# A change to a kernel

A Trainium2 kernel in raw Bass. Each change is traced through the code before it is run; then its result is given, and at the end why.

## The inputs

From the reference program:

~~~python
kernel_name = 'mk_macaron_d1_jaxref_r4_83dea8'
~~~

The reference program's inputs, by name, type and shape:

~~~text
L0_attn_x: float32 [4, 512, 512]
L0_attn_qkv_w: float32 [16, 48]
L0_attn_conv_w0: float32 [8, 1, 3, 3]
L0_attn_conv_b0: float32 [8]
L0_attn_conv_w1: float32 [8, 1, 3, 3]
L0_attn_conv_b1: float32 [8]
L0_attn_proj_w: float32 [16, 16]
L0_attn_proj_b: float32 [16]
L0_attn_ln_w: float32 [16]
L0_attn_ln_b: float32 [16]
L0_ffn_w12: float32 [8, 512, 512]
L0_ffn_w3: float32 [8, 512, 256]
L0_ffn_router_w: float32 [8, 512]
L0_ffn_expert_bias: float32 [8]
L0_ffn_sw1: float32 [2048, 512]
L0_ffn_sw2: float32 [2048, 512]
L0_ffn_sw3: float32 [512, 2048]
~~~

## The kernel

This version passes the check below. Parts that the changes do not touch are left out, as marked.

~~~python
from contextlib import ExitStack
import concourse.bass as bass
from concourse import mybir
ALU = mybir.AluOpType
ACT = mybir.ActivationFunctionType
AX = mybir.AxisListType
F32 = mybir.dt.float32
BF16 = mybir.dt.bfloat16
I32 = mybir.dt.int32
P = 128
EPS = 1e-5
class Count:
    def __init__(self, sem):
        self.sem = sem
# ... lines 15 to 24 left out
    def sync(self):
        if self.value() == 0:
            return
        self.eng.wait_ge(self.c.sem, self.value())
def macaron(nc, x, wall, rwT, ebias, qkvw, projw, projb, convw, convb, lnw, lnb, out):
    ROWS, D = x.shape
    NDC = D // P
    E = rwT.shape[1]
    NU = (wall.shape[0] - 1) // 2
    WW = wall.shape[2]
    HC = 256
    KT = HC // P
    NT = ROWS // P
    IMG = 512
    TI = IMG // P
    IMAGES = ROWS // IMG
    NB = (2 * ROWS + E * (P - 1)) // P
    C = qkvw.shape[0]
    H = C // 2
    WL = 8
    NTOK = WL * WL
    PL = NTOK * H
    HALVES = 2 * IMAGES
    AP1 = NTOK * C
    SCALE = float(H) ** -0.5
    GU = 2 * NDC * HC
    W3OFF = GU
    PASSES = ((0, 0), (0, 1), (1, 0))
    UNIT = NU * KT
    UNITS = 2 * IMAGES
    SLOTS_ALL = UNITS * UNIT
    ROUTED_AT = (UNIT + 8, 7 * UNIT + 4)
    assert W3OFF + KT * D == WW and NB == 39 and UNIT == 16 and NU == E and NT == 16
    x1p = nc.dram_tensor("x1p", [ROWS, D], F32).ap()
    x1d = nc.dram_tensor("x1d", [ROWS, D], F32).ap()
    xln2 = nc.dram_tensor("xln2", [ROWS, D], F32).ap()
    attd = nc.dram_tensor("attd", [ROWS, D], F32).ap()
    x2d = nc.dram_tensor("x2d", [ROWS, D], F32).ap()
    x2p = nc.dram_tensor("x2p", [ROWS, D], F32).ap()
    xnd = nc.dram_tensor("xnd", [ROWS, D], F32).ap()
    sorted_y = nc.dram_tensor("sorted_y", [NB * P, D], F32).ap()
    xT3d = nc.dram_tensor("xT3d", [P, 2, NDC, IMG], BF16).ap()
    wsplit = nc.dram_tensor("wsplit", [NU, P, 2, WW], BF16).ap()
    ctx = ExitStack()
    with ctx:
        def sb(name, shape, dt=F32):
            return ctx.enter_context(nc.sbuf_tensor(name, shape, dt))
        banks = [ctx.enter_context(nc.psum_tensor(f"bank{i}", [P, 512], F32)) for i in range(8)]
        psG, psU, psD, psS = banks[0], banks[1], banks[2:6], banks[6:8]
        wr = sb("wr", [P, E, 2, WW], BF16)
        wb = sb("wb", [P, 2, 2, WW], BF16)
        xT = [sb(f"xT{i}", [P, 2, NDC, IMG], BF16) for i in range(2)]
        hs = sb("hs", [P, 2, 2, IMG], BF16)
        sgh = sb("sgh", [P, 2, IMG])
        rows = sb("rows", [P, 9, D])
        R_TOK, R_TMP, R_QKV = 2 * AP1, 3 * AP1, 4 * AP1
        R_SMALL = R_QKV + 2 * 6 * PL
        region = sb("region", [P, R_SMALL + 3 * NTOK])
        WIDE = 2 * AP1
        ident = sb("ident", [P, P])
        identb = sb("identb", [P, P], BF16)
        tri = sb("tri", [P, P])
        ones = sb("ones", [P, P])
        ones3 = sb("ones3", [3, P], BF16)
        rw = sb("rw", [P, NDC, E])
        eb = sb("eb", [P, E])
        iota8 = sb("iota8", [P, E])
# ... lines 92 to 109 left out
        scores = sb("scores", [P, NT, E])
# ... lines 111 to 114 left out
        def S(name):
            if name not in sems:
                sems[name] = Count(ctx.enter_context(nc.semaphore(name)))
            return sems[name]
# ... lines 119 to 128 left out
        def words(at, n, dt=F32):
            a = region[:, at:at + n]
            return a if dt == F32 else a.bitcast(dt)
        def T(q):
            return rows[:, q, :]
        def wide(at):
            return words(at, WIDE, BF16).rearrange("p (a c r) -> p a c r", a=2, c=NDC)
        smalls = rows[:, 4:9, :].rearrange("p a d -> p (a d)")
        msum_of = smalls[:, 0:NT * E].rearrange("p (t e) -> p t e", t=NT)
        ranked = smalls[:, 5 * D - 2 * P:5 * D]
        at_row = smalls[:, 0:1024].bitcast(BF16).rearrange("p (t r) -> p t r", t=NT)
        reached = smalls[:, 1024:1344].bitcast(BF16).rearrange("p (t k) -> p t k", t=NT)
        in_block = smalls[:, 1344:1656].bitcast(BF16).rearrange("p (t k) -> p t k", t=NT)
        named = smalls[:, 1664:2288].bitcast(BF16).rearrange("p (t k) -> p t k", t=NT)
        lists = smalls[:, 2288:2444].rearrange("p (h k) -> p h k", h=2)
        blocks, row = smalls[:, 2444:2460], smalls[:, 2460:2476]
        SCRATCH = wr[:, E - 1].rearrange("p a w -> p (a w)").bitcast(F32)
        projf, pbf, cbcol, mean8, bprod, brow, brest = (SCRATCH[:, a:a + n] for a, n in (
            (0, P), (P, P), (2 * P, 1), (2 * P + 8, 8), (3 * P, P), (D, 4 * P), (2 * D, 4 * P)))
        bpart = [SCRATCH[:, (3 + q) * D:(3 + q) * D + 2 * P].bitcast(BF16) for q in range(3)]
        def image_of(u):
            return u // IMAGES, u % IMAGES
        XT = [xT[0], xT[1], wide(0), wide(WIDE), xT[0], xT[1], xT[0], wide(0)]
        XT_READ = [xT[0], xT[1], xT[0], xT[1], xT[0], xT[1], xT[0], wide(0)]
        def order_of(u):
            return list(range(NU)) if u % 2 == 0 else list(range(NU - 1, -1, -1))
        def chunk(s):
            return order_of(s // UNIT)[s % UNIT // KT]
        raw = [words(R_QKV + q * WW, WW) for q in range(2)]
        SPLITS = []
        for w in range(NU):
            SPLITS += [(2 * w - 2, "gu", w), (2 * w - 1, "down", w)]
        for ex in range(E):
            at = 2 * ex + 4 if ex < E - 1 else UNIT + 3
            SPLITS += [(at, "gu", NU + ex), (at + 1, "down", NU + ex)]
        SPLITS.sort(key=lambda p: p[0])
        SPLIT_NO = {(kind, n): k for k, (_, kind, n) in enumerate(SPLITS)}
        def splits_at(s):
            return [(kind, n) for at, kind, n in SPLITS if at == s]
        def split_part(kind, n):
            cols = slice(0, GU) if kind == "gu" else slice(GU, WW)
            return (wr[:, n - NU] if n >= NU else wb[:, n % 2]), cols
        def raw_of(n):
            if NU <= n < NU + E - 2:
                return wr[:, n - NU + 1].rearrange("p a w -> p (a w)").bitcast(F32)
            return raw[n % 2]
        def raw_wait(e, kind, n):
            if n >= NU:
                e.wait_ge(S(f"expert_loaded{n - NU}").sem, 16)
            elif kind == "gu":
                e.wait_ge(S(f"raw_gu_loaded{n % 2}").sem, 16 * (n // 2 + 1))
            else:
                e.wait_ge(S(f"raw_down_loaded{n % 2}").sem, 16 * (n // 2 + 1))
        def act_split(e, kind, n):
            dst, cols = split_part(kind, n)
            raw_wait(e, kind, n)
            if kind == "gu" and 2 <= n < NU:
                e.wait_ge(S("h_u").sem, 2 * n - 2)
                e.wait_ge(S(f"split_stored{n % 2}").sem, 16 * (n // 2))
            if kind == "down" and 2 <= n < NU:
                e.wait_ge(S("h_d").sem, 4 * (2 * n - 2))
            if kind == "gu" and NU < n < NU + E - 1:
                e.wait_ge(S("w_low").sem, split_done("down", n - 1))
            if kind == "gu" and n == NU + E - 1:
                e.wait_ge(S("bias_moved").sem, 48)
            e.activation(dst[:, 0, cols], raw_of(n)[:, cols], ACT.Copy).then_inc(S("w_high").sem, 1)
        def vec_split(e, kind, n):
            dst, cols = split_part(kind, n)
            e.wait_ge(S("w_high").sem, SPLIT_NO[kind, n] + 1)
            e.tensor_tensor(dst[:, 1, cols], raw_of(n)[:, cols], dst[:, 0, cols], ALU.subtract).then_inc(S("w_low").sem, 1)
        def split_done(kind, n):
            return SPLIT_NO[kind, n] + 1
        def load_raw(e, n):
            q = n % 2
            src = wall[2 * n if n < NU else 2 * (n - NU) + 1].rearrange("p w -> p w")
            if 2 <= n < NU or n >= NU + E - 2:
                e.wait_ge(S("w_low").sem, split_done("down", n - 2 if n < NU else n - E))
            if n >= NU:
                e.dma_start(raw_of(n), src).then_inc(S(f"expert_loaded{n - NU}").sem, 16)
                return
            e.dma_start(raw[q][:, 0:GU], src[:, 0:GU]).then_inc(S(f"raw_gu_loaded{q}").sem, 16)
            e.dma_start(raw[q][:, GU:WW], src[:, GU:WW]).then_inc(S(f"raw_down_loaded{q}").sem, 16)
        def store_split(e, w):
            e.wait_ge(S("w_low").sem, split_done("down", w))
            e.dma_start(wsplit[w], wb[:, w % 2]).then_inc(S(f"split_stored{w % 2}").sem, 16)
        def raws_at(s):
            if s % 2 == 0 and 0 <= s < 2 * (NU - 2):
                return [s // 2 + 2]
            if s % 2 == 1 and 0 < s < 2 * (E - 2):
                return [NU + s // 2]
            return [NU + E - 2] if s == 2 * NU - 4 else [NU + E - 1] if s == 2 * NU - 2 else []
        def chunk_loaded(u, m):
            w = order_of(u)[m]
            return w % 2, 16 * (3 * (u - 1) + (m - 2) // 2 + 1)
        def load_gu(e, s):
            u, m = s // UNIT, s % UNIT // KT + 2
            w = order_of(u)[m]
            if u == 1:
                e.wait_ge(S(f"split_stored{w % 2}").sem, 16 * NU // 2)
            e.wait_ge(S("h_u").sem, s + 1)
            e.dma_start(wb[:, w % 2, :, 0:GU], wsplit[w, :, :, 0:GU]).then_inc(S(f"gu_loaded{w % 2}").sem, 16)
        def load_down(e, s):
            u, m = s // UNIT, s % UNIT // KT + 2
            w = order_of(u)[m]
            e.wait_ge(S("h_d").sem, 4 * (s + 1))
            e.dma_start(wb[:, w % 2, :, GU:WW], wsplit[w, :, :, GU:WW]).then_inc(S(f"down_loaded{w % 2}").sem, 16)
        def reload_after(s):
            return s >= UNIT and s % 2 == 1 and s % UNIT < UNIT - 2 * KT
        def kept(n):
            return 16 * (n // 2 + 1)
        def tile_slot(n):
            return TILE_SLOT[n]
        def row_of(n):
            t = n % NT
            return slice(t * P, (t + 1) * P)
        class Prep:
            def __init__(self, n):
                self.n, self.f, self.i, self.tt = n, n // NT, n % NT // TI, n % TI
                self.j = n - NT
                self.q = n % 2
                self.xr = T(4 + self.q) if self.f else T(n % 4)
# ... lines 250 to 286 left out
            def vec_norm(self, e):
# ... lines 288 to 292 left out
                e.tensor_scalar(self.xc, self.xr, mv[:, self.q, 0:1], rstd[:, self.q, :], ALU.subtract,
# ... lines 294 to 299 left out
            def act_rows(self, e, ps):
                if self.n:
                    e.wait_ge(S("p_lo").sem, self.n)
                if self.f and self.tt == 0 and self.i < IMAGES - 1:
                    e.wait_ge(S("h_u").sem, UNIT * (self.i + 2 + 1))
# ... lines 305 to 307 left out
            def vec_low(self, e):
                e.wait_ge(S("side_read").sem, piece("rows", self.n))
                e.tensor_tensor(self.to[:, 1, :, self.cols], self.xT32.rearrange("p (c r) -> p c r", c=NDC),
                                self.to[:, 0, :, self.cols], ALU.subtract).then_inc(S("p_lo").sem, 1)
            def pe_logits(self, e, ps):
                e.wait_ge(S("side_read").sem, piece("rows", self.n))
                for c in range(NDC):
                    m = e.matmul(ps[:, 0:E], self.xT32[:, c * P:(c + 1) * P], rw[:, c, :],
                                 start=(c == 0), stop=(c == NDC - 1))
                m.then_inc(S("side_made").sem, 1)
            def act_logits(self, e, ps):
                e.activation(scores[:, self.n % NT, :], ps[:, 0:E], ACT.Copy).then_inc(S("side_read").sem, 1)
# ... lines 320 to 329 left out
        EVACS = [(UNIT, 0, x, x1p, False), (ROUTED_AT[0], 1, x, x1p, False), (2 * UNIT, 1, x1p, x1d, True),
                 (3 * UNIT, 2, x1p, x1d, True), (4 * UNIT, 3, x1p, x1d, True), (5 * UNIT, 0, x2d, x2p, False),
                 (6 * UNIT, 1, x2d, x2p, False), (7 * UNIT, 2, x2d, x2p, False), (ROUTED_AT[1], 3, x2d, x2p, False),
                 (8 * UNIT, 3, None, out, False)]
        EV_AT = [ev[0] for ev in EVACS]
        EV_STORED = [16 * (v + 1 + sum(ev[4] for ev in EVACS[:v + 1])) for v in range(len(EVACS))]
        EV_LOAD = [at - 5 for at in EV_AT]
        EV_LOAD[1], EV_LOAD[2], EV_LOAD[8] = EV_AT[1] - 4, EV_AT[2] - 2, EV_AT[8] - 3
        LAST = len(EVACS) - 1
        class Evac:
# ... lines 340 to 375 left out
            def vec_norm(self, e):
                for tt in range(TI):
                    e.wait_ge(S("ev_rstd").sem, 4 * self.k + tt + 1)
                    e.wait_ge(S(f"ev_stored{tt}").sem, EV_STORED[self.v] - 16)
                    e.tensor_scalar(T(tt), T(tt), mv[:, 4 + tt, 0:1], rstd[:, 4 + tt, :], ALU.subtract,
# ... lines 381 to 401 left out
        class Combine:
# ... lines 403 to 459 left out
            def vec_norm(self, e):
                q = 2 + self.m % 2
                e.wait_ge(S("c_rstd").sem, self.m + 1)
                e.tensor_scalar(self.a, self.r, mv[:, q, 0:1], rstd[:, q, :], ALU.subtract,
# ... lines 464 to 472 left out
        def pe_ranks(e, f, ps):
            e.wait_ge(S("p_m").sem, f + 1)
            msum = msum_of.rearrange("p t e -> p (t e)")
            e.matmul(ps[:, 0:NT * E], tri[:], msum, start=True, stop=True)
            e.matmul(ps[:, P:P + NT * E], ones[:], msum, start=True, stop=True,
# ... lines 478 to 480 left out
        def vec_list(e, o, f, k):
# ... lines 482 to 484 left out
            e.wait_ge(S("side_made").sem, piece("list", f, 0) if k else piece("ranks", f))
# ... lines 486 to 493 left out
            then(e.tensor_tensor(in_block, reached[:, :, 0:NB], reached[:, :, 1:NB + 1], ALU.subtract))
# ... lines 495 to 509 left out
        def route(e, o, f):
            at = 0
            small = []
            for shape in ((NT, E),) * 6 + ((NT + 1, E),) + ((NT, 1),) * 6 + ((E, 1),) * 2 + ((NB, E), (NB, 1)):
                n = shape[0] * shape[1]
                a = smalls[:, NT * E + at:NT * E + at + n]
                at += n
                small.append(a.rearrange("p (a b) -> p a b", a=shape[0]) if shape[1] > 1 else a)
            assert NT * E + at <= 5 * D - 2 * P
            sel, eq, sel2, rank, oh0, oh1, tp, mx, mn, den, slotf, wsel0, wsel1, nblk, bend, cmpb, bexpf = small
            oh, wsel, msum, par = (oh0, oh1), (wsel0, wsel1), msum_of, f
            c8 = smalls[:, NT * E:2 * NT * E].rearrange("p (e t) -> p e t", e=E)
            big = [P, NT, E]
            tot = ranked[:, P:P + NT * E].rearrange("p (t e) -> p t e", t=NT)
            inside = ranked[:, 0:NT * E].rearrange("p (t e) -> p t e", t=NT)
# ... lines 525 to 572 left out
            then(e.memset(tp[:, 0, :], 0.0))
            yield
            e.wait_ge(S("side_read").sem, piece("ranks", f))
            yield
            for t in range(NT):
                then(e.tensor_tensor(tp[:, t + 1, :], tp[:, t, :], tot[:, t, :], ALU.add))
                yield
            then(e.tensor_tensor(c8, tp[:, NT, :][:, :, None].to_broadcast([P, E, NT]),
                                 edges[:, 0:NT][:, None, :].to_broadcast([P, E, NT]), ALU.is_gt))
# ... lines 582 to 586 left out
            for k in range(1, E):
                then(e.tensor_tensor(bend[:, k:k + 1], bend[:, k - 1:k], nblk[:, k:k + 1], ALU.add))
                yield
            then(e.tensor_tensor(cmpb, bidx[:][:, :, None].to_broadcast([P, NB, E]),
                                 bend[:, None, :].to_broadcast([P, NB, E]), ALU.is_ge))
# ... lines 592 to 594 left out
            then(e.tensor_scalar(bexp[:, par, :], bexpf, float(E - 1), None, ALU.min))
            yield
            then(e.tensor_tensor(nblk, bend, nblk, ALU.subtract))
# ... lines 598 to 600 left out
            then(e.tensor_tensor(rank, tp[:, 0:NT, :], inside, ALU.add))
# ... lines 602 to 622 left out
        def attention_constants(e, o):
            w4 = projf.rearrange("p (t c) -> p t c", t=8)
            full = [P, 8, C]
            def centre(dst, src, n, m):
# ... lines 627 to 630 left out
                o.sync()
                yield
                o.do(e.tensor_tensor(dst, src, m[:, :, None].to_broadcast([n, 8, C]), ALU.subtract))
                o.sync()
                yield
            e.wait_ge(S("side_read").sem, piece("bias", 0))
            o.do(e.tensor_tensor(pbf[0:1, :], pbf[0:1, :], bprod[0:1, :], ALU.add))
            o.sync()
            yield
            yield from centre(wproj[:, :, 0, :], w4, P, mean8)
            o.do(e.tensor_tensor(wproj[:, :, 1, :], wproj[:, :, 0, :], lw[:][:, None, :].to_broadcast(full), ALU.mult))
            b4 = brow.rearrange("p (g t s c) -> p g t s c", g=2, t=8, s=2)
            for g in range(2):
                yield from centre(b4[0:1, g, :, 0, :], pbf[0:1, :].rearrange("p (t c) -> p t c", t=8), 1, mean8[0:1, :])
                o.do(e.tensor_tensor(b4[0:1, g, :, 1, :], b4[0:1, g, :, 0, :],
                                     lw[0:1, :][:, None, :].to_broadcast([1, 8, C]), ALU.mult))
                o.sync()
                yield
            src = brow
            for q in range(3):
                o.do(e.tensor_copy(bpart[q][0:1, :], src[0:1, :]))
                o.sync()
                yield
                if q < 2:
                    o.do(e.tensor_tensor(brest[0:1, :], src[0:1, :], bpart[q][0:1, :], ALU.subtract))
                    o.sync()
                    yield
                    src = brest
            e.engine_nop().then_inc(S("bias_parts").sem, 1)
            yield
        HALF_MOVES = 16 * 8
        BIAS_SLOT, BIAS_STEPS = UNIT - 2, (5, 5, 4, 4)
        CONST_SLOT = 2
        LOADED, STATS, NORMED, ROWS, LOGITS = range(5)
        D_SLOT = [ROUTED_AT[0] + 5 + 35 * h // 4 for h in range(HALVES)]
        B_SLOT = D_SLOT[1:] + [D_SLOT[-1] + 8]
        NORM_SLOT = [b + 2 for b in B_SLOT[:-1]] + [B_SLOT[-1] + 2]
        OUT_AT = [((n + 1, 4), (n + 1, 5)) for n in NORM_SLOT]
        TILE = []
        for n in range(NT):
            at = n - 7 if n < 4 else n - 4
            loaded = None if n < 4 else TILE[n - 4][NORMED] + 1
            TILE.append((loaded, at, at + 1, (at + 2, 0), (at + 2, 3 if n < 4 else 4)))
        for i in range(IMAGES):
            ready = OUT_AT[2 * i + 1][1][0] + 1
            if i < IMAGES - 1:
                for k, at in enumerate((ready + 1, ready + 2, ready + 4, ready + 5)):
                    TILE.append((at - 1 if k else ready, at, at + 1, (at + 2, 0), (at + 2, 4)))
            else:
                for at in (ready + 1, ready + 2):
                    TILE.append((at, at, at, (at + 1, 1), (at + 1, 2)))
                    TILE.append((at, at, at, (at + 1, 3), (at + 1, 5)))
        START = TILE[0][STATS]
        SIGMOID_SLOT = [TILE[NT * f + NT - 1][LOGITS][0] for f in range(2)]
        ROUTE_SLOT = [s + 1 for s in SIGMOID_SLOT]
        LIST_SLOT = [s + 4 for s in ROUTE_SLOT]
        assert all(LIST_SLOT[f] + 3 < ROUTED_AT[f] for f in range(2))
        PIECES = [t[ROWS] + ("rows", n, 0) for n, t in enumerate(TILE)]
        PIECES += [t[LOGITS] + ("logits", n, 0) for n, t in enumerate(TILE)]
        PIECES += [(ROUTE_SLOT[f] + 1, 3, "ranks", f, 0) for f in range(2)]
        PIECES += [(LIST_SLOT[f] + 1 + k, 4, "list", f, k) for f in range(2) for k in range(2)]
        PIECES += [(BIAS_SLOT - 1, 5, "bias", 0, 0)]
        for h in range(HALVES):
            d, b, end = D_SLOT[h], B_SLOT[h], h == HALVES - 1
            PIECES += [(d - 2, m, "turn", h, m) for m in range(2)]
            PIECES += [(d - 2, 2 + g, "qkv", h, g) if g < 4 else (d - 1, g - 4, "qkv", h, g) for g in range(WL)]
            PIECES += [(b, 4 + m, "back", h, m) for m in range(2)]
            PIECES += [(b + 1, (0, 1, 3, 4)[k], "proj", h, k) for k in range(4)]
            PIECES += [OUT_AT[h][m] + ("out", h, m) for m in range(2)]
        PIECES.sort(key=lambda p: p[:2])
        PIECE_NO = {p[2:]: k for k, p in enumerate(PIECES)}
        def pieces_at(s, pos):
            return [(k, p[2:]) for k, p in enumerate(PIECES) if p[:2] == (s, pos)]
        def piece(kind, n, m=0):
            return PIECE_NO[kind, n, m] + 1
        def pieces_before(s):
            return sum(p[0] < s for p in PIECES)
        def lows_at(s, early):
            return [n for n, t in enumerate(TILE) if t[ROWS][0] == s and (t[ROWS][1] == 0) == early]
        WORKS = [("scores", 0, x) for x in range(4)] + [("max", 0, 0)] + [("scores", 1, x) for x in range(4)] + [
            ("max", 1, 0), ("sums", 0, 0)] + [("values", 0, x) for x in range(4)] + [("sums", 1, 0)] + [
            ("values", 1, x) for x in range(4)] + [("merge", 0, 0)]
        SHARE = {"scores": 2.5, "values": 2.6, "max": 1.5, "sums": 1.3, "merge": 2.8}
        PE_SHARE = {"rows": 0.7, "logits": 0.6, "turn": 0.7, "qkv": 0.65, "back": 0.7, "proj": 1.2, "out": 0.7}
        def spare(h, s):
            left = 7.5 - 0.8 + sum(PE_SHARE.get(p[2], 1.0) for p in PIECES if p[0] == s)
            left -= sum(2.2 * (t[STATS] == s) + 0.6 * (t[NORMED] == s) + 0.7 * (t[ROWS][0] == s) for t in TILE)
            left -= 5.5 * (s in NORM_SLOT) + 2.8 * (s in EV_AT)
            left -= sum((1.5 + 2.0 * (m < TI)) * (at == s) for m, at in enumerate(COMBINE_SLOT))
            return max(left, 0.5)
        COMBINE_SLOT = [ROUTED_AT[0] + 2 * (m // 3) + m % 3 // 2 for m in range(8)]
        COMBINE_SLOT += [2 * UNIT + 3 + 2 * (m // 3) + m % 3 // 2 for m in range(8)]
        COMBINE_SLOT += [ROUTED_AT[1] + 2 * (m // 3) + m % 3 // 2 for m in range(NT)]
        WORK_SLOT = []
        for h, (d, b) in enumerate(zip(D_SLOT, B_SLOT)):
            left = [spare(h, s) for s in range(d, b)]
            rate = sum(left) / sum(SHARE[w[0]] for w in WORKS)
            at, room, done = d, left[0], 0.0
            WORK_SLOT.append({})
            for w in WORKS:
                cost = SHARE[w[0]] * rate
                while done + cost / 2 > room and at < b - 1:
                    at += 1
                    room += left[at - d]
                done += cost
                WORK_SLOT[-1][w] = at
        EXP_SLOT = [[at["max", r, 0] + 1 for r in range(2)] for at in WORK_SLOT]
        CONV_SLOT = EXP_SLOT
        def works_at(h, s):
            return [w for w in WORKS if WORK_SLOT[h][w] == s]
        class Half:
            def __init__(self, h):
                self.h, self.b = h, h // 2
                q = h % 2
                at = R_QKV + q * 6 * PL
                self.qkv = words(at, 6 * PL)
                self.plane = [words(at + k * PL, PL) for k in range(6)]
                self.V, self.Q, self.K = ([self.plane[k] for k in pair] for pair in ((0, 5), (1, 3), (2, 4)))
                self.sco = words(q * AP1, AP1)
# ... lines 750 to 773 left out
            def sp_reload(self, e):
                e.wait_ge(S("side_made").sem, piece("qkv", min(self.h + 1, HALVES - 1), WL - 1))
# ... lines 776 to 818 left out
            def vec_work(self, e, o, kind, r, k):
# ... lines 820 to 830 left out
                elif kind == "max":
# ... lines 832 to 835 left out
                    e.tensor_tensor(s3, s3, self.inv[r][:, :, None].to_broadcast([P, NTOK, WL]),
                                    ALU.subtract).then_inc(S("t_s").sem, 1)
# ... lines 838 to 940 left out
                e.activation(dst, ps[:].rearrange("p (j g) -> p j g", j=4), ACT.Copy).then_inc(S("side_read").sem, 1)
        def preps(s, stage):
            return [Prep(n) for n in range(2 * NT) if TILE[n][stage] == s]
        def combines(s):
            return [Combine(m) for m in range(2 * NT) if COMBINE_SLOT[m] == s]
        def evac_after(s):
            return [Evac(v) for v, at in enumerate(EV_AT) if at == s and s not in ROUTED_AT]
        def evac_ln_at(s):
            return [Evac(v) for v, at in enumerate(EV_AT) if at + 1 == s and EVACS[v][4]]
        at = [R_QKV]
        def take(n, dt=F32):
            a = words(at[0], n, dt)
            at[0] += n
            assert at[0] <= R_SMALL
            return a
        RX = 3
        xs = [take(D) for _ in range(RX)]
        xsT = [take(D, BF16).rearrange("p (a n) -> p a n", a=2) for _ in range(2)]
        sg = [take(HC) for _ in range(2)]
        hf = [take(HC) for _ in range(2)]
        hb = [take(HC, BF16).rearrange("p (a n) -> p a n", a=2) for _ in range(2)]
        hT = [take(HC, BF16).rearrange("p (a k n) -> p a k n", a=2, k=KT) for _ in range(2)]
        yo = [take(D) for _ in range(2)]
        psH, psX, psHT, psY = banks[0:2], banks[6], banks[7][:].bitcast(BF16)[:, 0:2 * HC], banks[4:6]
        with nc.Block() as blk:
            @blk.sync
            def _(e):
                for n in range(4):
                    Prep(n).sp_load(e)
                load_raw(e, 0)
                load_raw(e, 1)
                def slot(s):
                    for p in preps(s, LOADED):
                        p.sp_load(e)
                    for v in range(LAST):
                        if s == EV_LOAD[v]:
                            Evac(v).sp_load(e)
                    for ev in evac_after(s):
                        ev.sp_store(e)
                    for ev in evac_ln_at(s):
                        ev.sp_store_ln(e)
                    for c in combines(s):
                        c.sp_store(e)
                    for c in combines(s + 1):
                        if c.m % NT >= WAYS:
                            c.sp_load(e)
                    for p in preps(s, NORMED):
                        p.sp_store(e)
                    if s == UNIT:
                        e.wait_ge(S("p_lo").sem, NT)
                        e.wait_ge(S("h_u").sem, UNIT)
                        e.dma_start(xT[0][:], wide(0)).then_inc(S("x_moved").sem, 16)
                        e.dma_start(xT3d, wide(WIDE)).then_inc(S("x3_kept").sem, 16)
                    if s == 2 * UNIT + 1:
                        e.wait_ge(S("x3_kept").sem, 16)
                        e.wait_ge(S("h_u").sem, 2 * UNIT)
                        e.dma_start(xT[1][:], xT3d).then_inc(S("x_moved").sem, 16)
                    if 0 <= s < UNIT and s % 2 == 0:
                        store_split(e, s // 2)
                    for n in raws_at(s):
                        load_raw(e, n)
                    for h in range(HALVES):
                        if s == D_SLOT[h] - (3 if h < 1 else 4):
                            Half(h).sp_load(e)
                        if s == B_SLOT[h]:
                            Half(h).sp_reload(e)
                        if s == OUT_AT[h][1][0]:
                            Half(h).sp_store(e)
                def routed(f):
                    Evac(8 if f else 1).sp_store(e)
                    for k in range(NB):
                        e.wait_ge(S("r_yo").sem, NB * f + k + 1)
                        e.dma_start(sorted_y[k * P:(k + 1) * P, :], yo[k % 2]).then_inc(S(f"y_stored{k % 2}").sem, 16)
                    for m in range(WAYS):
                        Combine(NT * f + m).sp_load(e)
                for s in range(START, SLOTS_ALL):
                    if s in ROUTED_AT:
                        routed(ROUTED_AT.index(s))
                    slot(s)
                Evac(LAST).sp_store(e)
                evacuated(e, LAST)
                combined(e, KEPT)
            @blk.tensor
            def _(e):
                expert = {}
                e.wait_ge(S("router_loaded").sem, 16)
                e.wait_ge(S("ident_ready").sem, 1)
                def products(ps, s, gu, name, between):
                    w, k, xt = chunk(s), s % 2, XT_READ[s // UNIT]
                    i = 0
                    for c in range(NDC):
                        if c == NDC // 2:
                            sides(s, between)
                        for wp, xp in PASSES:
                            at = gu * NDC * HC + c * HC + k * P
                            m = e.matmul(ps[:], wb[:, w % 2, wp, at:at + P], xt[:, xp, c, :],
                                         start=(i == 0), stop=(i == 3 * NDC - 1))
                            i += 1
                    m.then_inc(S(name).sem, 1)
                def down(s, tt):
                    w, k = chunk(s), s % 2
                    first, last = s == 0 or s in EV_AT, s + 1 in EV_AT
                    if first and s:
                        e.wait_ge(S("ev").sem, 4 * EV_AT.index(s) + tt + 1)
                    if s in ROUTED_AT and tt >= 2:
                        e.wait_ge(S("r_yo").sem, NB * (ROUTED_AT.index(s) + 1))
                    for i, (wp, hp) in enumerate(PASSES):
                        at = W3OFF + k * D
                        m = e.matmul(psD[tt][:], hs[:, s % 2, hp, tt * P:(tt + 1) * P], wb[:, w % 2, wp, at:at + D],
                                     start=(first and i == 0), stop=(last and i == 2))
                    m.then_inc(S("h_d").sem, 1)
                def down_ready(s):
                    e.wait_ge(S("h_lo").sem, s + 1)
                    if s % 2 == 0:
                        if s < UNIT:
                            e.wait_ge(S("w_low").sem, split_done("down", chunk(s)))
                        elif s % UNIT >= 2 * KT:
                            q, v = chunk_loaded(s // UNIT, s % UNIT // KT)
                            e.wait_ge(S(f"down_loaded{q}").sem, v)
                def sides(s, pos):
                    for k, (kind, n, m) in pieces_at(s, pos):
# ... lines 1062 to 1068 left out
                        elif kind == "ranks":
# ... lines 1070 to 1084 left out
                def slot(s):
                    u = s // UNIT
# ... lines 1087 to 1090 left out
                    if s % UNIT == 0:
# ... lines 1092 to 1094 left out
                    if s % 2 == 0:
                        if s < UNIT:
                            e.wait_ge(S("w_low").sem, split_done("gu", chunk(s)))
                        elif s % UNIT >= 2 * KT:
                            q, v = chunk_loaded(u, s % UNIT // KT)
                            e.wait_ge(S(f"gu_loaded{q}").sem, v)
                    if s in ROUTED_AT:
                        e.wait_ge(S("r_mul").sem, NB * (ROUTED_AT.index(s) + 1))
# ... lines 1103 to 1110 left out
                    behind = s > 0 and s not in ROUTED_AT
# ... lines 1112 to 1124 left out
                def routed(f):
                    def rows_T(k):
# ... lines 1127 to 1130 left out
                        for c in range(NDC):
                            m = e.transpose(psX[:, c * P:(c + 1) * P], xs[q][:, c * P:(c + 1) * P], ident[:])
# ... lines 1133 to 1135 left out
                    def up(k, between):
                        expert[k] = e.value_load(bexp[0:1, f, k:k + 1], min_val=0, max_val=E - 1)
# ... lines 1138 to 1141 left out
                        for c in range(NDC):
                            if c == NDC // 2:
                                between()
                            for wp, xp in PASSES:
                                m = e.matmul(psH[k % 2][:], xsT[k % 2][:, xp, c * P:(c + 1) * P],
# ... lines 1147 to 1174 left out
                    e.wait_ge(S("side_read").sem, pieces_before(ROUTED_AT[f]))
                    e.wait_ge(S("h_mul").sem, ROUTED_AT[f])
# ... lines 1177 to 1186 left out
                for s in range(START, SLOTS_ALL):
                    if s in ROUTED_AT:
                        flush(s - 1)
                        routed(ROUTED_AT.index(s))
# ... lines 1191 to 1193 left out
            def _(e):
# ... lines 1195 to 1214 left out
                def sides(s, pos):
                    for k, (kind, n, m) in pieces_at(s, pos):
# ... lines 1217 to 1222 left out
                        elif kind == "ranks":
# ... lines 1224 to 1238 left out
                def slot(s):
                    sides(s, 0)
                    if s >= 0:
                        if s >= 2:
                            e.wait_ge(S("h_lo").sem, s - 1)
                        e.wait_ge(S("h_g").sem, s + 1)
                        e.activation(sgh[:, s % 2, :], psG[:], ACT.Silu).then_inc(S("h_silu").sem, 1)
# ... lines 1246 to 1250 left out
                    if s >= 0:
# ... lines 1252 to 1254 left out
                        e.activation(hs[:, s % 2, 0, :], sgh[:, s % 2, :], ACT.Copy).then_inc(S("h_hi").sem, 1)
# ... lines 1256 to 1259 left out
                    const_load(s - CONST_SLOT)
                    if s == BIAS_SLOT + len(BIAS_STEPS):
                        bias_move(e)
                    sides(s, 4)
                    for h in range(HALVES):
                        if s == NORM_SLOT[h]:
# ... lines 1266 to 1274 left out
                def routed(f):
                    def rows_hi(k):
# ... lines 1277 to 1279 left out
                        e.activation(xsT[k % 2][:, 0, :], psX[:], ACT.Copy).then_inc(S("r_hi").sem, 1)
# ... lines 1281 to 1302 left out
                for s in range(START, SLOTS_ALL):
                    if s in ROUTED_AT:
                        routed(ROUTED_AT.index(s))
                    slot(s)
            @blk.gpsimd
            def _(e):
                o = Own(e, own["pool"])
                o.do(e.memset(ones[:], 1.0))
                o.sync()
                o.do(e.affine_select(out=ident[:], in_=ones[:], pattern=[[-1, P]], compare_op=ALU.is_equal,
                                     fill=0.0, base=0, channel_multiplier=1))
                o.do(e.memset(nhalf[:], -0.5))
                o.sync()
                e.engine_nop().then_inc(S("ident_ready").sem, 1)
                def other_constants():
                    o.do(e.tensor_copy(identb[:], ident[:]))
                    o.do(e.memset(wqkv[:], 0.0))
                    o.do(e.memset(projf, 0.0))
                    o.do(e.memset(ones3[:], 1.0))
                    o.do(e.iota(iota8[:], pattern=[[1, E]], base=-E, channel_multiplier=0, allow_small_or_imprecise_dtypes=True))
                    o.do(e.iota(edges[:], pattern=[[P, NB + 1]], base=0, channel_multiplier=0, allow_small_or_imprecise_dtypes=True))
                    o.do(e.iota(below[:], pattern=[[1, P]], base=-P, channel_multiplier=0, allow_small_or_imprecise_dtypes=True))
                    o.do(e.iota(lane[:], pattern=[[0, 1]], base=0, channel_multiplier=1, allow_small_or_imprecise_dtypes=True))
                    o.do(e.iota(tile_no[:], pattern=[[1, NT]], base=0, channel_multiplier=0, allow_small_or_imprecise_dtypes=True))
                    o.do(e.iota(bidx[:], pattern=[[1, NB]], base=0, channel_multiplier=0, allow_small_or_imprecise_dtypes=True))
                    o.do(e.affine_select(out=tri[:], in_=ones[:], pattern=[[1, P]], compare_op=ALU.is_gt,
                                         fill=0.0, base=0, channel_multiplier=-1))
                    o.sync()
                    e.engine_nop().then_inc(c_zero.sem, 1)
                def gather_rows(f, k):
                    if k == 0:
                        e.wait_ge(S("idx_ready").sem, f + 1)
                        e.wait_ge(S("w_low").sem, len(SPLITS))
                    if k >= RX:
                        e.wait_ge(S("r_T").sem, NB * f + k - RX + 1)
                    e.indirect_dma_start(out=xs[k % RX], out_offset=None, in_=xnd,
                                         in_offset=bass.IndirectOffsetOnAxis(ap=idxs[:, k:k + 1], axis=0)
                                         ).then_inc(S(f"rows_gathered{k % RX}").sem, 16)
                def slot(s):
                    if s >= 0:
                        e.wait_ge(S("h_hi").sem, s + 1)
                        e.tensor_tensor(hs[:, s % 2, 1, :], sgh[:, s % 2, :], hs[:, s % 2, 0, :],
                                        ALU.subtract).then_inc(S("h_lo").sem, 1)
                    for p in preps(s, STATS):
                        p.pool_rstd(e)
                    for ev in evac_after(s):
                        if ev.ln:
                            ev.pool_rstd(e)
                    for c in combines(s):
                        if c.ln:
                            c.pool_rstd(e)
                    for c in combines(s + 1):
                        if c.m % NT >= WAYS:
                            c.pool_gather(e)
                    for f in range(2):
                        if s == ROUTED_AT[f] - 1:
                            for k in range(RX):
                                gather_rows(f, k)
                    if s == 1:
                        other_constants()
                    for h in range(HALVES):
                        for r in range(2):
                            if s == CONV_SLOT[h][r]:
                                Half(h).pool_conv(e, o, r)
                        if s == NORM_SLOT[h] - 1:
                            Half(h).pool_resid(e)
                for s in range(START, SLOTS_ALL):
                    if s in ROUTED_AT:
                        f = ROUTED_AT.index(s)
                        for k in range(RX, NB):
                            gather_rows(f, k)
                        for m in range(WAYS):
                            Combine(NT * f + m).pool_gather(e)
                    slot(s)
            @blk.vector
            def _(e):
                o = Own(e, own["dve"])
                e.wait_ge(S("ident_ready").sem, 1)
                routing = [None, None]
                def slot(s):
                    for n in lows_at(s, True):
                        Prep(n).vec_low(e)
                    if s >= 0:
                        e.wait_ge(S("h_silu").sem, s + 1)
                        e.wait_ge(S("h_u").sem, s + 1)
                        e.tensor_tensor(sgh[:, s % 2, :], psU[:], sgh[:, s % 2, :], ALU.mult).then_inc(S("h_mul").sem, 1)
                    for ev in evac_after(s):
                        ev.vec_sum(e, o)
                    for p in preps(s, NORMED):
                        if TILE[p.n][STATS] < s:
                            p.vec_norm(e)
                    for n in lows_at(s, False):
                        Prep(n).vec_low(e)
                    for ev in evac_ln_at(s):
                        ev.vec_norm(e)
                    for p in preps(s, STATS):
                        p.vec_stats(e, o)
                    for p in preps(s, NORMED):
                        if TILE[p.n][STATS] == s:
                            p.vec_norm(e)
                    for c in combines(s):
                        c.vec_sum(e, o)
                    for c in combines(s):
                        if c.ln:
                            c.vec_norm(e)
                    for kind, n in splits_at(s):
                        vec_split(e, kind, n)
                    for f in range(2):
                        k = s - ROUTE_SLOT[f]
                        if k == 0:
                            if f == 0:
                                e.wait_ge(c_in.sem, CONSTS)
                            routing[f] = route(e, o, f)
                        if 0 <= k <= 3:
                            advance(routing[f], (CHOSEN, WEIGHTS, PLACED // 2, PLACED - PLACED // 2)[k])
                        if 0 <= s - LIST_SLOT[f] <= 1:
                            vec_list(e, o, f, s - LIST_SLOT[f])
                        if s == LIST_SLOT[f] + 3:
                            vec_idx(e, o, f)
                    if s == BIAS_SLOT:
                        routing.append(attention_constants(e, o))
                    if BIAS_SLOT <= s < BIAS_SLOT + len(BIAS_STEPS):
                        advance(routing[2], BIAS_STEPS[s - BIAS_SLOT])
                    for h in range(HALVES):
                        if s == NORM_SLOT[h]:
                            Half(h).vec_spread(e, o)
                    for h in range(HALVES):
                        for kind, r, k in works_at(h, s):
                            Half(h).vec_work(e, o, kind, r, k)
                    for h in range(HALVES):
                        if s == NORM_SLOT[h]:
                            Half(h).vec_finish(e, o)
                def routed(f):
                    Evac(8 if f else 1).vec_sum(e, o)
                    def rows_lo(k):
                        e.wait_ge(S("r_hi").sem, NB * f + k + 1)
                        e.tensor_tensor(xsT[k % 2][:, 1, :], psX[:], xsT[k % 2][:, 0, :],
                                        ALU.subtract).then_inc(S("r_lo").sem, 1)
                    def hidden(k):
# ... lines 1442 to 1447 left out
                        e.tensor_tensor(hb[k % 2][:, 1, :], hf[k % 2], hb[k % 2][:, 0, :],
                                        ALU.subtract).then_inc(S("r_hbl").sem, 1)
# ... lines 1450 to 1462 left out
                for s in range(START, SLOTS_ALL):
                    if s in ROUTED_AT:
                        routed(ROUTED_AT.index(s))
                    slot(s)
                Evac(LAST).vec_sum(e, o)
def kernel(L0_attn_x, L0_attn_qkv_w, L0_attn_conv_w0, L0_attn_conv_b0, L0_attn_conv_w1, L0_attn_conv_b1, L0_attn_proj_w,
# ... lines 1469 to 1474 left out
    B, R, D = L0_attn_x.shape
    E = L0_ffn_w12.shape[0]
    NU = L0_ffn_sw1.shape[0] // 256
# ... lines 1478 to 1483 left out
    sw3 = A(L0_ffn_sw3).reshape(D, NU, 256).transpose(1, 0, 2)
    wsh = np.concatenate([up_words(L0_ffn_sw1, NU), up_words(L0_ffn_sw2, NU), down_words(sw3, NU)], 2)
    wrt = np.concatenate([up_words(L0_ffn_w12, E), down_words(A(L0_ffn_w3), E)], 2)
    arrays = {
        "x": A(L0_attn_x).reshape(B * R, D),
        "wall": np.concatenate([np.stack([wsh, wrt], 1).reshape(2 * NU, P, -1), wsh[:1]], 0),
# ... lines 1490 to 1506 left out
~~~

## The check

Each version is built for the chip and then run in the instruction-level simulator with its race detector on. The run must end, and the outputs must be finite and agree with the reference within bounds. A version can fail by a data race, a semaphore race, a deadlock, NaN or inf, wrong values, a read of memory that it has not written, or a refusal by the build. The simulator fills memory that was never written with NaN and refuses most reads of bytes that still belong to an earlier tile.

## Change 1, to the kernel above

~~~diff
--- before.py
+++ after.py
@@ -1008,6 +1008,8 @@
                             Half(h).sp_store(e)
                 def routed(f):
                     Evac(8 if f else 1).sp_store(e)
+                    e.dma_start(xsT[0].rearrange("p a (c n) -> p (a c) n", c=4), xs[0].bitcast(BF16), transpose=True).then_inc(S("tp").sem, 16)
+                    e.wait_ge(S("tp").sem, 16*(f+1))
                     for k in range(NB):
                         e.wait_ge(S("r_yo").sem, NB * f + k + 1)
                         e.dma_start(sorted_y[k * P:(k + 1) * P, :], yo[k % 2]).then_inc(S(f"y_stored{k % 2}").sem, 16)
~~~

### Trace

1. The diff has one hunk, in `routed(f)` of the sync block, after `Evac(8 if f else 1).sp_store(e)`. It adds a DMA transpose from `xs[0].bitcast(BF16)` into `xsT[0].rearrange("p a (c n) -> p (a c) n", c=4)`, with a new semaphore "tp" incremented by 16, and a wait for `16*(f+1)` on the same queue. No PSUM bank is touched.

2. Shapes. `xs` comes from `take(D)` on `region`, F32, so `xs[0]` is [128, D]. `psX` is bank 6, 512 fp32 wide, and `rows_hi` copies `psX[:]` into `xsT[k % 2][:, 0, :]`, so D = 512 and NDC = 4. `xs[0].bitcast(BF16)` is [128, 1024]. `xsT[0]` is `take(D, BF16)`, 512 words as 1024 bf16, rearranged to [128, 2, 512]. The new view is [128, 8, 128]: (a c) merges with strides 512 and 128, which is uniform. A transpose of [128, 1024] into 8 blocks of 128 by 128 fits. Dtype is 2-byte, 128 is a multiple of 16, the destination is SBUF, the issuer is SP. By the Trainium skill's DMA page these constraints are met.

3. Semaphore "tp". `S(name)` creates it at first use. Only this DMA increments it: 16 at f = 0, 32 at f = 1. The wait follows each increment, so the wait on 16 is met by one DMA, the wait on 32 by both. Nothing closes on itself: the DMA waits for nothing but earlier SP instructions. No deadlock arises from this wait alone.

4. Who writes `xs[0]` before the read? On gpsimd, slot ROUTED_AT[f] - 1 runs `gather_rows(f, k)` for k = 0, 1, 2; k = 0 writes `xs[0]` by indirect DMA with `.then_inc(S("rows_gathered0").sem, 16)`. Does SP wait for `rows_gathered0`? The printed SP code in `routed` has only the `sp_store` of Evac, whose body is left out. An evac store waits for evacuated rows, a count from the "ev" side; "rows_gathered" has no visible place in it. The gather waits for `idx_ready` and `w_low`; the transpose waits for neither. So the read of `xs[0]` is unordered against the gather's write.

5. Could the order follow indirectly from Evac? `down` for tt < 2 at slot ROUTED_AT is gated by "ev", and the evacuation is `vec_sum` on vector, first thing in vector's `routed`. It precedes `rows_lo`, which is the consumer chain of the gathers. Vector evacuates without a printed wait on a gather. Thus the store can start before the gather lands.

6. Destination `xsT[0]`. ACT writes it in `rows_hi(0)`: `e.activation(xsT[k % 2][:, 0, :], psX[:], ACT.Copy)`, and vector writes the low half in `rows_lo(0)`; PE reads it in `up(0)`. Do any of these wait on "tp"? No other engine names it. Thus the DMA write of `xsT[0]` is concurrent with ACT's write for k = 0, and with PE's read. The printed SP waits for `r_yo` come after the transpose, so they order nothing before it. These two writes are a second unordered pair, and it holds in both passes f = 0 and 1.

7. The same bytes earlier: `at[0] = R_QKV`, and `raw[q] = words(R_QKV + q*WW, WW)`. GU = 2·4·256 = 2048, WW = 2048 + 2·512 = 3072, so raw occupies R_QKV to R_QKV+6144. `xs` takes 0..1536 and `xsT[0]` takes 1536..2048, inside `raw[0]`. At f = 0, raw readers are `act_split`/`vec_split`; the gather waits `w_low` for `len(SPLITS)` because of this. The transpose does not. SP itself waited on `w_low` in `load_raw(e, NU + E - 2)` only for an earlier split; expert NU+E-2 uses `raw[(NU+E-2) % 2]`, even, so `raw[0]`, split at slots 2(E-2)+4 and after.

8. Is there a tool that would refuse sooner? The source bytes were written by raw loads, so no unwritten read is certain, and at f = 0 they hold finite values or gathered rows. The 2-byte transpose against the gathers on GpSimd, which do not transpose, raises no stream conflict. A build refusal would need a rule on the 3-D destination; step 2 found the shape regular.

9. Values: if the transpose lands after ACT's write, the products are garbage; if before, they are harmless. That depends on timing, while the missing order does not. The forecast is a race reported by the detector on `xs[0]` against the gather or on `xsT[0]` against ACT and vector.

Verdict before the run: it fails with a data race (chance of passing: 3 in 100).

### Result

The version failed with a data race.

~~~text
RaceCondition: Single-core race (core 0)
READ(region) without proper synchronization with prior op WRITE(region) that updates rows_gathered0 to 16, but this READ only waited on rows_gathered0 >= 0. Both are SDMA packets (numbered per (queue, engine) ring, over the whole run, in the order their producers registered them): prior is packets on SWDGE queue 0 (qPoolDynamic) engines 0,1,2,3,4,5,6,7,8,9,10,11,12,13,14,15 (#0 on engine 0); current is packets on HWDGE queue of SP (qSPDynamicHW) engines 0,1,2,3,4,5,6,7,8,9,10,11,12,13,14,15 (#82 on engine 0): different DMA queues, and nothing but a waited semaphore orders packets across queues [cut]
Prior Instruction I-19081 :  PL DMACopy out=[dt.float32@region_set+4096:[[10432, 128], [1, 512]]] in=[dt.float32@xnd_set:[[512, 2048], [1, 512]], dt.int32@idxs_set:[[39, 128], [1, 1]], R[Pool_last_index_19079]] queue=qPoolDynamic mode=Copy oob_is_err=True cce_op=AluOpType.bypass single_packet=False ant_dge_precooked=False  update:S[rows_gathered0]+=16
Current Instruction I-193 :  SP DmaTransposeAnt out=[dt.bfloat16@region_set+11264:[[20864, 128], [128, 8], [1, 128]]] in=[dt.bfloat16@region_set+8192:[[20864, 128], [1, 1024]]] tile_src_rows=16 tile_src_cols=128  update:S[tp]+=16
~~~

## Trying a fix

Step 4 found it: I-193 reads `xs[0]` (element 8192, bf16) against gather I-19081 (4096, fp32), having waited for `rows_gathered0` >= 0, not 16. Step 6's destination race remains. SP must wait for 16, then 224 (`NB // RX` = 13); PE's first transpose must wait for "tp".

~~~diff
--- before.py
+++ after.py
@@ -1009,4 +1009,5 @@
                 def routed(f):
                     Evac(8 if f else 1).sp_store(e)
+                    e.wait_ge(S("rows_gathered0").sem, 16 * (NB // RX * f + 1))
                     e.dma_start(xsT[0].rearrange("p a (c n) -> p (a c) n", c=4), xs[0].bitcast(BF16), transpose=True).then_inc(S("tp").sem, 16)
                     e.wait_ge(S("tp").sem, 16*(f+1))
@@ -1127,4 +1128,6 @@
                 def routed(f):
                     def rows_T(k):
+                        if k == 0:
+                            e.wait_ge(S("tp").sem, 16 * (f + 1))
                         q = k % RX
                         e.wait_ge(S(f"rows_gathered{q}").sem, gathered(f, k))
~~~

The gather's own `w_low` wait also covers `raw[0]`. PE's wait puts `r_T`, hence gather 3's overwrite of `xs[0]`, after the DMA read; likely `rows_hi` waits for that PE product too, so both rewrites of `xsT[0]` follow. Gather 0 is issued one slot earlier and the evacuation needs only earlier products, so no cycle shows. The risk is a left-out wait or an older use of the attention planes at f = 1. Chance of passing: 85 in 100.

The patched version produced NaN or inf.

~~~text
NonfiniteError: region has 255 nan elements, 0.194549560546875%
~~~

### A second try, on top of the first

The first fault is gone; the run shows no race, and another fault that it hid now shows. 255 NaN elements at 0.1945% means 131072 elements, 128 by 1024: the size of `xs[0].bitcast(BF16)`. `xs[0]` holds fp32, so every other bf16 element there is the low half of a word, with arbitrary bits. About one in 256 of those 65536 has an all-ones exponent, some 256, which fits 255. The added DMA line treats these halves as numbers. One repair is to give the transpose true bf16 values. Pool can round `xs[0]` into a 256-word buffer after gather 0: the `take` calls use 5632 of 6144 words. The 512 values per partition then go to `xsT[0][:, 0, :]` as four blocks.

~~~diff
--- before.py
+++ after.py
@@ -962,4 +962,5 @@
         hT = [take(HC, BF16).rearrange("p (a k n) -> p a k n", a=2, k=KT) for _ in range(2)]
         yo = [take(D) for _ in range(2)]
+        xb = take(D // 2, BF16)
         psH, psX, psHT, psY = banks[0:2], banks[6], banks[7][:].bitcast(BF16)[:, 0:2 * HC], banks[4:6]
         with nc.Block() as blk:
@@ -1009,6 +1010,6 @@
                 def routed(f):
                     Evac(8 if f else 1).sp_store(e)
-                    e.wait_ge(S("rows_gathered0").sem, 16 * (NB // RX * f + 1))
-                    e.dma_start(xsT[0].rearrange("p a (c n) -> p (a c) n", c=4), xs[0].bitcast(BF16), transpose=True).then_inc(S("tp").sem, 16)
+                    e.wait_ge(S("rows_rounded").sem, f + 1)
+                    e.dma_start(xsT[0][:, 0, :].rearrange("p (c n) -> p c n", c=4), xb, transpose=True).then_inc(S("tp").sem, 16)
                     e.wait_ge(S("tp").sem, 16*(f+1))
                     for k in range(NB):
@@ -1375,4 +1376,6 @@
                     if s in ROUTED_AT:
                         f = ROUTED_AT.index(s)
+                        e.wait_ge(S("rows_gathered0").sem, 16 * (NB // RX * f + 1))
+                        e.tensor_copy(xb, xs[0]).then_inc(S("rows_rounded").sem, 1)
                         for k in range(RX, NB):
                             gather_rows(f, k)
~~~

The rounded rows are finite bf16, and the buffer ends at word 5888 of 6144. Pool's earlier `w_low` wait orders its copy after the uses of `raw[1]`; SP follows through "rows_rounded", PE through "tp", and gather 3 through `r_T`. No new wait depends on a later step. The risks are one more semaphore, the four-block form of the transpose, and a left-out use of the last attention plane at f = 1. Chance of passing: 86 in 100.

The patched version passed the check.

The run confirms a build and simulation without race or NaN (not run on a chip). The patch cures both faults but gives up a part: four rounded blocks fill `xsT[0][:, 0, :]` instead of eight. TensorE's first transposes now wait for the DMA, and Pool waits for gather 0 before it issues its later gathers. The order of `rows_hi` and the evacuation's needs were guesses at left-out lines. "the size of `xs[0].bitcast(BF16)`" fits `xsT[0]` too. No wait was tested alone.

## Why change 1 failed

As the message puts it, nothing but a waited semaphore orders packets across queues; by the Trainium skill's DMA page the gather's full completion count shows that it has landed. Before the change, no printed SP line of `routed` touched `xs[0]` or `xsT[0]`.

The second fault has its own rule: a bitcast changes no bits, so finite fp32 words need not be finite when read as bf16. The low half of a word holds mantissa bits only, and they can form an all-ones exponent. A transpose that is to move bf16 values needs a source that holds bf16 values; fp32 data has to be converted first.

A chip would likely be harmed by the original change, though not by the reported read alone, since its bytes go only to `xsT[0]`. That write is unordered with ACT's and VectorE's writes and TensorE's reads of `xsT[0]`, so a late landing could corrupt block 0. Not run.

The trace in hindsight. The forecast of a race was right, and step 4 decided it. The build accepted the transpose, which settles the doubt of step 8 about refusal. Step 8's "finite values or gathered rows" missed the second fault: the words are finite as fp32, not necessarily as bf16. Step 2 checked the element size but not the meaning of the values. Steps 4 and 5 rested on the left-out bodies of `Evac`; the message settles that they give SP no such order.

The destination race of step 6 was not reported. The patched version orders the transpose after Pool's `w_low` wait and before TensorE's first transposes. Step 4 considered only the gather of k = 0; gathers with later k divisible by 3 also write `xs[0]`, and the wait on "tp" in `rows_T(0)` holds them back through `r_T`.

To carry over. When a DMA is added, check that its issue is ordered after the completion of each earlier DMA that writes its source, on its own queue or another, for instance by a wait of the issuing engine for the full completion count or through an engine that waited (as SP does here through "rows_rounded"), and that the engines using its destination are ordered against it; a wait placed after the new DMA orders nothing before it. Check too that the source holds values of the dtype it is read as: a bitcast converts nothing.
